# A change to a kernel

A Trainium2 kernel in raw Bass. Each change is traced through the code before it is run; then its result is given, and at the end why.

## The inputs

The reference program's inputs, by name, type and shape:

~~~text
x: float32 [8, 128, 256]
ctx_2048: float32 [8, 128, 256]
mask_BxS2_bk0: bool [8, 128]
g_xattn: float32 [4]
g_ffn: float32 [4]
L0_xattn_Wq: float32 [256, 256]
L0_xattn_Wk: float32 [256, 256]
L0_xattn_Wv: float32 [256, 256]
L0_ffn_w_gate: float32 [1024, 256]
L0_ffn_w_up: float32 [1024, 256]
L0_ffn_w_down: float32 [256, 1024]
L1_xattn_ln_w: float32 [256]
L1_xattn_ln_b: float32 [256]
L1_xattn_wq: float32 [2048, 256]
L1_xattn_wq_scale: float32 []
L1_xattn_q_in_scale: float32 [256]
L1_xattn_wqx: float32 [2048, 256]
L1_xattn_wqx_scale: float32 []
L1_xattn_qx_in_scale: float32 [256]
L1_xattn_wk: float32 [1024, 256]
L1_xattn_wk_scale: float32 []
L1_xattn_k_in_scale: float32 [256]
L1_xattn_wv: float32 [1024, 256]
L1_xattn_wv_scale: float32 []
L1_xattn_v_in_scale: float32 [256]
L1_xattn_w_kv_x: float32 [2048, 256]
L1_xattn_qln_w: float32 [128]
L1_xattn_qln_b: float32 [128]
L1_xattn_kln_w: float32 [128]
L1_xattn_kln_b: float32 [128]
L1_xattn_qxln_w: float32 [128]
L1_xattn_qxln_b: float32 [128]
L1_xattn_kxln_w: float32 [128]
L1_xattn_kxln_b: float32 [128]
L1_xattn_wproj: float32 [256, 4096]
L1_xattn_proj_w_scale: float32 []
L1_xattn_proj_in_scale: float32 []
L1_xattn_proj_smooth: float32 [4096]
L1_ffn_ln1_w: float32 [256]
L1_ffn_ln2_w: float32 [256]
L1_ffn_Wq: float32 [256, 256]
L1_ffn_Wk: float32 [256, 256]
L1_ffn_Wv: float32 [256, 256]
L1_ffn_Wo: float32 [256, 256]
L1_ffn_A: float32 [256, 16]
L1_ffn_B: float32 [16, 1024]
L1_ffn_W_in_base: float32 [1024, 256]
L1_ffn_W_up_base: float32 [1024, 256]
L1_ffn_W_down: float32 [256, 1024]
L2_xattn_Wq: float32 [256, 256]
L2_xattn_bq: float32 [256]
L2_xattn_Wkv: float32 [256, 512]
L2_xattn_bkv: float32 [512]
L2_xattn_Wp: float32 [256, 256]
L2_xattn_bp: float32 [256]
L2_ffn_gate_w: float32 [256, 8]
L2_ffn_w1: float32 [8, 256, 128]
L2_ffn_b1: float32 [8, 128]
L2_ffn_w2: float32 [8, 128, 256]
L2_ffn_b2: float32 [8, 256]
L2_ffn_shared_w1: float32 [256, 256]
L2_ffn_shared_b1: float32 [256]
L2_ffn_shared_w2: float32 [256, 256]
L2_ffn_shared_b2: float32 [256]
L3_ffn_SU_ug: float32 [256]
L3_ffn_SU_dp: float32 [1024]
L3_ffn_Wscale_ug: float32 [2048]
L3_ffn_Wscale_dp: float32 [256]
L3_ffn_W_up: float32 [1024, 256]
L3_ffn_W_gate: float32 [1024, 256]
L3_ffn_W_down: float32 [256, 1024]
~~~

## The kernel

This version passes the check below. Parts that the changes do not touch are left out, as marked.

~~~python
from contextlib import ExitStack
import concourse.bass as bass
from concourse import mybir
ALU = mybir.AluOpType
ACT = mybir.ActivationFunctionType
AX = mybir.AxisListType
F32 = mybir.dt.float32
BF16 = mybir.dt.bfloat16
U8 = mybir.dt.uint8
U16 = mybir.dt.uint16
P = 128
NB = 8
D = 256
KC = D // P
G = 2
STEPS = NB // G
FF = 1024
FC = FF // P
MAGIC = 1.5 * 2.0 ** 23
NEG = -1.0e30
class Flag:
    def __init__(self, sem, per=1):
        self.sem, self.per, self.base = sem, per, 0
    def at(self, i, g, k=0):
        return self.nth(i, G * k + g)
    def nth(self, i, n):
        return i * (G * self.per) + (self.base + n + 1)
class StepFlag(Flag):
    def at(self, i, k=0):
        return i * self.per + (self.base + k + 1)
class Chain:
    def __init__(self, eng, sem):
        self.eng, self.sem, self.n = eng, sem, 0
    def link(self, ins):
        ins.then_inc(self.sem, 1)
        self.n += 1
        self.eng.wait_ge(self.sem, self.n)
    def mark(self, ins):
        ins.then_inc(self.sem, 1)
        self.n += 1
        return self.n
    def wait(self, n):
        self.eng.wait_ge(self.sem, n)
    def restart(self):
        if self.n:
            self.eng.wait_ge(self.sem, self.n)
            self.eng.sem_clear(self.sem)
            self.n = 0
def program(nc, t, out, layers=8):
    with ExitStack() as ctx:
        def sb(name, shape, dt=F32):
            return ctx.enter_context(nc.sbuf_tensor(name, shape, dt))
        def sem(name):
            return ctx.enter_context(nc.semaphore(name))
        def flag(name, per=1):
# ... lines 56 to 61 stand in the diff
        stats = sb("stats", [P, G, 6])
        moments = sb("moments", [P, G, 2])
        rstd = sb("rstd", [P, G, 1])
        small = sb("small", [P, G, 112])
        eps5 = sb("eps5", [P, 1])
        minus_half = sb("minus_half", [P, 96])
        ident = sb("ident", [P, P])
        ident_b = sb("ident_b", [P, P], BF16)
# ... lines 70 to 73 left out
        root = sb("root", [P, 2, 64])
        ctxT = sb("ctxT", [P, G, KC, P])
        PS = ctx.enter_context(nc.psum_tensor("PS", [P, NB, 512], F32))
        def bank(g, n):
            return PS[:, 4 * g + n, :]
        def banks(g, n):
            return PS[:, 4 * g + n:4 * g + n + 2, :].rearrange("p a b -> p (a b)")
        work = sb("work", [P, G, 6144])
# ... lines 82 to 84 left out
        def view(tile, at, *shape, dt=F32):
            n = 1
            for s in shape:
                n *= s
            words = n * (2 if dt in (BF16, U16) else 4) // 4
            v = tile[:, at:at + words]
            if dt != F32:
                v = v.bitcast(dt)
            names = ["a", "b", "c", "d", "e"][:len(shape)]
            if len(shape) > 1:
                v = v.rearrange(f"p ({' '.join(names)}) -> p {' '.join(names)}", **dict(zip(names, shape)))
            return v, at + words
# ... lines 97 to 103 left out
        prepared = sem("prepared")
        PREPARED = {3: 1, 4: 2, 7: 3}
        out_stored = sem("out_stored")
        ctx_in = [sem(f"ctx_in{g}") for g in range(G)]
        ctx_read = [sem(f"ctx_read{g}") for g in range(G)]
        ctx_base = [0]
        def ctx_loaded(eng, i, g):
            eng.wait_ge(ctx_in[g], i * 16 + 16 * (ctx_base[0] + 1))
        stats_ready = flag("stats_ready")
        rstd_ready = flag("rstd_ready")
        xn_ready = flag("xn_ready")
        xnT_done = flag("xnT_done")
        xT_ready = flag("xT_ready")
# ... lines 117 to 121 left out
        def norm_stats(ch, i, units=range(G)):
            for u in units:
                ch.link(nc.vector.bn_stats(stats[:, u % G, :], X[:, i * G + u, :]))
                nc.vector.bn_aggr(moments[:, u % G, :], stats[:, u % G, :]).then_inc(stats_ready.sem, 1)
        def norm_vector(dve, ch, i, again=None):
            norm_stats(ch, i)
            for g in range(G):
                b = i * G + g
                dve.wait_ge(rstd_ready.sem, rstd_ready.at(i, g))
# ... lines 131 to 135 left out
                else:
                    normed.then_inc(xn_ready.sem, 1)
        def norm_gpsimd(pool, ch, i, units=range(G)):
            for u in units:
                g = u % G
                pool.wait_ge(stats_ready.sem, stats_ready.nth(i, u))
                ch.link(nc.gpsimd.tensor_tensor(rstd[:, g, :], moments[:, g, 1:2], eps5[:], ALU.add))
                nc.gpsimd.tensor_tensor(rstd[:, g, :], rstd[:, g, :], minus_half[:, 0:1],
                                        ALU.pow).then_inc(rstd_ready.sem, 1)
        def norm_tensor(pe, i):
            for g in range(G):
                pe.wait_ge(xn_ready.sem, xn_ready.at(i, g))
                for k in range(KC):
                    last = nc.tensor.transpose(bank(g, 0)[:, k * P:(k + 1) * P], xn[:, g, k * P:(k + 1) * P], ident[:])
                last.then_inc(xnT_done.sem, 1)
        def norm_scalar(act, i):
            for g in range(G):
                act.wait_ge(xnT_done.sem, xnT_done.at(i, g))
                nc.scalar.copy(xT[:, :, g, :], bank(g, 0)[:, 0:D].rearrange("p (k t) -> p k t", k=KC)).then_inc(xT_ready.sem, 1)
# ... lines 155 to 178 left out
        wA_q, n_ = view(early, 0, KC, D)
        wA_kv, n_ = view(early, n_, KC, 2 * D)
        A_ = [{} for _ in range(G)]
        A_qkn = []
        for g in range(G):
            w, n_ = work[:, g, :], 0
# ... lines 185 to 187 left out
            A_[g]["qT"], n_ = view(w, n_, TA, P)
# ... lines 189 to 192 left out
        A_res = sb("A_res", [P, D])
        LOADS[0] += [(wA_q, "A_q"), (wA_kv, "A_kv")]
        def A_prepare(dve, ch):
            for g in range(G):
                ch.link(nc.vector.memset(A_[g]["v1"].rearrange("p h d -> p (h d)"), 0.0))
# ... lines 198 to 212 stand in the diff
        A_read = flag("A_read")
        A_read.base = 1
        PREP = (6, 7)
        def ctx_sync(sp, i):
            for g in range(G):
                sp.wait_ge(ctx_read[g], i + (ctx_base[0] + 1))
                sp.dma_start(ctxT[:, g], t["ctxT"][:, :, i * G + g, :]).then_inc(ctx_in[g], 16)
        def A_pipeline(eng, ch, first, slot):
            first(ch)
            if ch:
                ch.restart()
            with eng.Fori(0, STEPS - 1) as i:
                for u in range(G):
                    slot(ch, i, u, 2)
                if ch:
                    ch.restart()
            slot(ch, STEPS - 1, 0, 1)
            slot(ch, STEPS - 1, 1, 0)
        def A_tensor(pe):
            def turn_x(i, u):
                pe.wait_ge(xn_ready.sem, xn_ready.nth(i, u))
                for k in range(KC):
                    last = nc.tensor.transpose(PS[:, PREP[0], k * P:(k + 1) * P], xn[:, u % G, k * P:(k + 1) * P], ident[:])
                last.then_inc(xnT_done.sem, 1)
            def projections(i, u):
# ... lines 238 to 243 left out
                last.then_inc(ctx_read[g], 1)
                pe.wait_ge(xT_ready.sem, xT_ready.nth(i, u))
                for k in range(KC):
                    last = nc.tensor.matmul(PS[:, PREP[0], 0:D], xT[:, k, g, :], wA_q[:, k, :], start=k == 0, stop=k == KC - 1)
                last.then_inc(A_qkv.sem, 1)
            def turn(i, u, n):
                if n == 0:
                    pe.wait_ge(A_normed.sem, A_normed.nth(i, u))
# ... lines 252 to 259 left out
            def scores(i, u, half):
# ... lines 261 to 264 left out
                for j in range(4):
                    if r:
                        pe.wait_ge(A_exp.sem, A_exp.nth(i, 4 * r - 4 + j))
# ... lines 268 to 271 left out
                    last.then_inc(A_scores.sem, 1)
            def weigh(i, u, half):
# ... lines 274 to 276 left out
                for j in range(4):
                    pe.wait_ge(A_exp.sem, A_exp.nth(i, 4 * r + j))
# ... lines 279 to 281 left out
                last.then_inc(A_pv.sem, 1)
# ... lines 283 to 287 left out
            def first(ch):
                turn_x(0, 0)
                projections(0, 0)
                turn(0, 0, 0)
                turn(0, 0, 1)
# ... lines 293 to 313 left out
        def A_scalar(act, ch):
            def feature_major(i, u):
                act.wait_ge(xnT_done.sem, xnT_done.nth(i, u))
                nc.scalar.copy(xT[:, :, u % G, :], PS[:, PREP[0], 0:D].rearrange("p (k t) -> p k t", k=KC)).then_inc(xT_ready.sem, 1)
            def squares(i, u):
                g = u % G
                act.wait_ge(A_qkv.sem, A_qkv.nth(i, u))
                nc.scalar.activation(A_[g]["sq"][:, 0, :], PS[:, PREP[0], 0:D], ACT.Square)
                nc.scalar.activation(A_[g]["sq"][:, 1, :], PS[:, PREP[1], 0:D], ACT.Square).then_inc(A_sq.sem, 1)
                nc.scalar.copy(A_[g]["v1"][:, :, 0:DA], PS[:, PREP[1], D:2 * D].rearrange("p (h d) -> p h d", h=HA)).then_inc(A_vs.sem, 1)
# ... lines 324 to 327 left out
            def exps(i, u, half):
# ... lines 329 to 335 left out
            def first(ch):
                feature_major(0, 0)
                squares(0, 0)
                turned(0, 0)
                act.wait_ge(const_in, 64)
                nc.scalar.activation(gates[:], gates[:], ACT.Tanh).then_inc(gates_ready, 1)
# ... lines 342 to 360 left out
        def A_vector(dve, ch):
# ... lines 362 to 376 left out
                nc.vector.tensor_copy(A_[u % G][("qT", "kT")[n]][:, 4:8, :].rearrange("p a b -> p (a b)"),
                                      PS[:, PREP[1], :]).then_inc(A_turned_dve.sem, 1)
# ... lines 379 to 391 left out
            def first(ch):
                dve.sem_inc(A_read.sem, 1)
                norm_stats(ch, 0)
                for u in range(G):
                    normed_batch(dve, 0, u)
                normed(ch, 0, 0)
                turned(0, 0, 0)
                turned(0, 0, 1)
                dve.wait_ge(const_in, 64)
                dve.wait_ge(gates_ready, 1)
# ... lines 402 to 425 left out
        n_ = WPROJ
# ... lines 427 to 432 left out
        n_ = 1536
# ... lines 434 to 466 left out
        def B_weight_sums(dve, ch):
            dve.wait_ge(weights_in[1], weights_sent[1])
            for n in range(3):
                last = nc.vector.tensor_reduce(B_wscale[:, 0, n:n + 1], wB[n].rearrange("p a b -> p (a b)"), AX.X, ALU.add,
                                               apply_absolute_value=True)
# ... lines 472 to 490 left out
        def B_tensor(pe):
            def turn_x(i, u):
                pe.wait_ge(xn_ready.sem, xn_ready.nth(i, u))
                for k in range(KC):
                    last = nc.tensor.transpose(PS[:, 0, k * P:(k + 1) * P], xn[:, u % G, k * P:(k + 1) * P], ident[:])
                last.then_inc(xnT_done.sem, 1)
# ... lines 497 to 512 left out
                            last = nc.tensor.matmul(PS[:, at + n, :], B_[g]["qT"][:, k, :], qB[w][:, k, n * 512:(n + 1) * 512],
                                                    start=k == 0, stop=k == KC - 1)
                last.then_inc(B_gateup.sem, 1)
            def first(ch):
                turn_x(0, 0)
                rotate_x(0, 0)
                gate_and_up(0, 0)
# ... lines 520 to 546 left out
        def B_scalar(act, ch):
            def x_T(i, u):
                act.wait_ge(xnT_done.sem, xnT_done.nth(i, u))
                nc.scalar.copy(xT[:, :, u % G, :], PS[:, 0, 0:D].rearrange("p (k t) -> p k t", k=KC)).then_inc(xT_ready.sem, 1)
# ... lines 551 to 553 left out
                nc.scalar.copy(B_[g]["qT"].rearrange("p a b -> p (a b)"), PS[:, 0, 0:P].bitcast(BF16)).then_inc(B_qT.sem, 1)
                act.wait_ge(B_gateup.sem, B_gateup.nth(i, u))
                nc.scalar.activation(B_[g]["silu"], two(B_GATE), ACT.Silu, scale=small[:, g, 4:5]).then_inc(B_silu.sem, 1)
            def first(ch):
                x_T(0, 0)
                silu(0, 0)
# ... lines 560 to 582 left out
        def B_vector(dve, ch):
# ... lines 584 to 606 left out
            def first(ch):
                norm_stats(ch, 0)
                for u in range(G):
                    normed_batch(dve, 0, u)
                quantise_x(ch, 0, 0)
                hidden(ch, 0, 0)
# ... lines 613 to 636 left out
        wC, n_ = {}, 0
# ... lines 638 to 808 left out
            def first(ch):
                norm_stats(ch, 0)
                again(ch, 0)
                twice_normed(ch, 0)
                for n in (2, 3, 0):
                    for g in range(G):
                        dve.wait_ge(xT_ready.sem, xT_ready.at(0, g))
                        activations(ch, g, n)
            C_pipeline(dve, ch, first, [(2, largest), (3, probabilities), (5, rounded), (0, normed_k), (0, normed_q)], extra)
        def C_gpsimd(pool, ch):
# ... lines 819 to 840 left out
            def first(ch):
                norm_gpsimd(pool, ch, 0)
                again(ch, 0)
            C_pipeline(pool, ch, first, [(0, deviations)], extra)
        def C_scalar(act, ch):
# ... lines 846 to 873 left out
            def k_T(ch, i, u):
                if brings_kv(u):
                    g, r = unit(u)
                    h = 4 * (r // 4) + 2
                    act.wait_ge(C_kturned.sem, C_kturned.nth(i, kv_at(u)))
                    nc.scalar.activation(flat(C_[g]["kT"]), PS[:, TBANK, :], ACT.Identity, scale=c_head[:, h:h + 1],
                                         bias=c_head[:, h + 1:h + 2]).then_inc(C_kT.sem, 1)
            def q_T(ch, i, u):
                g, r = unit(u)
                h = 4 * (r // 4)
                act.wait_ge(C_qturned.sem, C_qturned.nth(i, u))
                nc.scalar.activation(flat(C_[g]["qT"]), PS[:, TBANK, :], ACT.Identity, scale=c_head[:, h:h + 1],
                                     bias=c_head[:, h + 1:h + 2]).then_inc(C_qT.sem, 1)
            def exps(ch, i, u):
# ... lines 888 to 893 left out
            def p_T(ch, i, u):
                act.wait_ge(C_pturned.sem, C_pturned.nth(i, u))
                nc.scalar.copy(flat(C_[u % G]["pT"]), PS[:, PBANK, :]).then_inc(C_pT.sem, 1)
            def extra(ch, i, n):
# ... lines 898 to 901 left out
        def C_tensor(pe):
            def turn_x(i):
                for g in range(G):
                    pe.wait_ge(xn_ready.sem, xn_ready.at(i, g))
                    for k in range(KC):
                        at = (g * KC + k) * P
                        last = nc.tensor.transpose(PS[:, VBANK, at:at + P], xn[:, g, k * P:(k + 1) * P], ident[:])
                    last.then_inc(xnT_done.sem, 1)
# ... lines 910 to 953 left out
            def scores(ch, i, u):
# ... lines 955 to 960 left out
                    last = nc.tensor.matmul(PS[:, SBANK, h * P:(h + 1) * P], c["qT"][:, h, :], c["kT"][:, 2 * (r % 2) + h // 2, :],
                                            start=True, stop=True)
# ... lines 963 to 970 left out
            def weigh(ch, i, u):
# ... lines 972 to 991 left out
            def extra(ch, i, n):
# ... lines 993 to 1000 left out
        n_ = 0
# ... lines 1002 to 1008 left out
        n_ = 0
# ... lines 1010 to 1019 left out
        D_p, n_ = view(work[:, 0, :], 0, 4, 4, P)
        D_pT, n_ = view(work[:, 0, :], n_, 2, 4, P)
        D_aoT, n_ = view(work[:, 0, :], n_, KC, G * P)
        D_mod, n_ = view(work[:, 0, :], n_, D)
        D_prod, n_ = view(work[:, 0, :], n_, D)
        D_xb, n_ = view(work[:, 0, :], n_, G, D)
        D_raw, n_ = view(work[:, 1, :], 0, KC, G, P)
        D_oT, n_ = view(work[:, 1, :], n_, 4, G, P)
        D_qk, n_ = view(work[:, 1, :], n_, 2, 4, D)
        D_v, n_ = view(work[:, 1, :], n_, G, 16, 32)
        D_silu, n_ = view(spare, 0, 2, 2 * D)
        D_m, n_ = view(spare, n_, 2, 2 * D)
# ... lines 1032 to 1064 left out
        for engine in (1, 2, 3):
# ... lines 1066 to 1199 left out
        def D_tensor(pe):
            pair = lambda src, k: src[:, k].rearrange("p g t -> p (g t)")
            def body(ch, i, s):
# ... lines 1203 to 1242 left out
                if s is not None:
                    for g in range(G):
                        pe.wait_ge(xn_ready.sem, xn_ready.at(s, g))
# ... lines 1246 to 1248 left out
                        last.then_inc(xnT_done.sem, 1)
                if i is not None:
                    down(0)
                if s is not None:
                    pe.wait_ge(xT_ready.sem, xT_ready.at(s, G - 1))
# ... lines 1254 to 1265 left out
                def scores(u):
# ... lines 1267 to 1277 left out
                def turn(u):
# ... lines 1279 to 1284 left out
                def weigh(u):
# ... lines 1286 to 1318 left out
        HE, DE, TE = 16, 16, 8
        ROWS = 64
        n_ = LATE_4
        wE = {}
# ... lines 1323 to 1325 left out
        E_bias, n_ = view(late, n_, 4 * D)
        LOADS[4].append((E_bias, "E_bias"))
        LATE_5 = n_
        E_kT, _ = view(early, 0, TE, NB * P, dt=BF16)
        E_vs = sb("E_vs", [P, 2, D])
        E_v, _ = view(work[:, 0, :], 4096, NB, D)
        E_vq, _ = view(work[:, 1, :], 5120, NB, D, dt=BF16)
        E_ = [{} for _ in range(G)]
        for g in range(G):
            w, n_ = work[:, g, :], 0
            E_[g]["stack"], n_ = view(w, n_, HE, 4, DE, dt=BF16)
            E_[g]["qT"], n_ = view(w, n_, TE, P, dt=BF16)
            E_[g]["t"], n_ = view(w, n_, D)
            E_[g]["u"], n_ = view(w, n_, D)
            E_[g]["e"], n_ = view(w, n_, 1024)
# ... lines 1341 to 1352 stand in the diff
        E_outread = flag("E_outread")
        E_qstack = flag("E_qstack")
        E_qturned = flag("E_qturned")
        E_qTs = flag("E_qTs")
        E_scores = flag("E_scores", HE)
        E_max = flag("E_max", HE)
        E_exp = flag("E_exp", HE)
        E_pb = flag("E_pb", HE)
        E_pturned = flag("E_pturned", HE)
        E_pT = flag("E_pT", HE)
        E_pv = flag("E_pv", HE)
# ... lines 1364 to 1367 left out
        WEIGHT_USERS.add((4, 4))
        heads16 = lambda v: v.rearrange("p (h d) -> p h d", h=16)
        over_d = lambda v: v.unsqueeze(2).broadcast_to([P, HE, DE])
        def E_before_sync(sp):
            with sp.Fori(0, STEPS) as i:
# ... lines 1373 to 1438 stand in the diff
        E_X, E_Q, E_STACK, E_OT, E_PROJ = 14, 16, 30, 36, 38
        def piece(n):
            g = n % G
            return (n - g if n - g in (E_X, E_Q, E_STACK, E_OT, E_PROJ) else None), g
        def E_slots(ch, i, slots, stages):
            for n in slots:
                what, g = piece(n)
                if last_step(i) and what in (E_X, E_Q, E_STACK):
# ... lines 1447 to 1452 left out
        def E_pipeline(eng, ch, first, stages):
            first(ch)
            E_slots(ch, 0, range(0, E_DEPTH), stages)
            if ch:
                ch.restart()
            with eng.Fori(0, STEPS - 1) as i:
                E_slots(ch, i, range(E_DEPTH, E_UNITS + E_DEPTH), stages)
                if ch:
# ... lines 1461 to 1483 stand in the diff
                    pe.wait_ge(E_qTs.sem, E_qTs.nth(i, g + G * (u // E_UNITS)))
                if u >= G:
                    pe.wait_ge(E_exp.sem, E_exp.nth(i, u - G))
                r = slice(ROWS * (h % 2), ROWS * (h % 2) + ROWS)
                for n in range(2):
                    last = nc.tensor.matmul(bank(g, 2 + n), E_[g]["qT"][r, h // 2, :], E_kT[r, h // 2, n * 512:(n + 1) * 512],
                                            start=True, stop=True)
                last.then_inc(E_scores.sem, 1)
            def turn(ch, i, u):
                g = u % G
                pe.wait_ge(E_pb.sem, E_pb.nth(i, u))
                if u >= G:
                    pe.wait_ge(E_pT.sem, E_pT.nth(i, u - G))
# ... lines 1497 to 1501 left out
                elif not last_step(i):
                    read = {E_X: xT_ready, E_Q: E_qread, E_STACK: E_qTs, None: None}[what]
                    if read:
                        pe.wait_ge(read.sem, read.at(i + 1, g))
                for b in range(NB):
                    last = nc.tensor.transpose(bank(g, 1).bitcast(BF16)[:, b * P:(b + 1) * P], E_[g]["pb"][:, b * P:(b + 1) * P], ident_b[:])
# ... lines 1508 to 1513 stand in the diff
                for b in range(NB):
                    last = nc.tensor.matmul(bank(g, 0)[:, h * DE:(h + 1) * DE], E_[g]["pT"][:, b, :], E_vq[:, b, h * DE:(h + 1) * DE],
                                            start=b == 0, stop=b == NB - 1)
                last.then_inc(E_pv.sem, 1)
            def extra(ch, i, n, what, g):
                if what is None:
                    return
# ... lines 1521 to 1531 stand in the diff
                        last = nc.tensor.transpose(bank(g, 1)[:, k * P:(k + 1) * P], E_[g]["t"][:, k * P:(k + 1) * P], ident[:])
                    last.then_inc(E_oturned.sem, 1)
                if what == E_PROJ:
                    pe.wait_ge(E_oTs.sem, E_oTs.at(i, g))
# ... lines 1536 to 1559 stand in the diff
                if u >= G:
                    act.wait_ge(E_pb.sem, E_pb.nth(i, u - G))
                nc.scalar.activation(E_[g]["e"], banks(g, 2), ACT.Exp, scale=small[:, g, h:h + 1],
# ... lines 1563 to 1611 stand in the diff
                                        5.541263545158426, ALU.mult, ALU.add).then_inc(E_max.sem, 1)
            def whole(ch, i, u):
                h, g = head_of(u), u % G
# ... lines 1615 to 1621 stand in the diff
                if what == E_PROJ:
                    dve.wait_ge(E_out.sem, E_out.at(i, g))
                    nc.vector.tensor_tensor(E_[g]["u"], bank(g, 1)[:, 0:D], E_bias[:, 3 * D:4 * D], ALU.add).then_inc(E_outread.sem, 1)
# ... lines 1625 to 1655 stand in the diff
        n_ = LATE_5
        wF = {}
        for name, a, w in (("gate", KC, NE), ("w1", KC, NE * P), ("w2", NE, D), ("sw1", KC, D), ("sw2", KC, D)):
            wF[name], n_ = view(late, n_, a, w)
            LOADS[5].append((wF[name], "F_" + name))
# ... lines 1661 to 1666 left out
        F_h, _ = view(work[:, 0, :], 0, 10, D)
# ... lines 1668 to 1685 left out
        def F_vector(dve, ch, i):
# ... lines 1687 to 1704 left out
            for g in range(G):
# ... lines 1706 to 1714 left out
                nc.vector.scalar_tensor_tensor(lo[g], one[g], s, lo[g], ALU.mult, ALU.add).then_inc(F_gates.sem, 1)
# ... lines 1716 to 1731 left out
        def F_scalar(act, ch, i):
# ... lines 1733 to 1742 left out
            for g in range(G):
                act.wait_ge(F_gturned.sem, F_gturned.at(i, g))
                nc.scalar.copy(F_[g]["gT"][0:NE, :], bank(g, 1)[0:NE, 0:P]).then_inc(F_gTs.sem, 1)
        HIDDEN = [bank(0, 2), bank(0, 3), bank(1, 2), bank(1, 3)]
        def F_tensor(pe, i):
            norm_tensor(pe, i)
            for g in range(G):
                pe.wait_ge(xT_ready.sem, xT_ready.at(i, g))
# ... lines 1751 to 1763 left out
            for g in range(G):
                pe.wait_ge(F_gates.sem, F_gates.at(i, g))
                nc.tensor.transpose(bank(g, 1)[0:NE, 0:P], small[:, g, 0:8], ident[:]).then_inc(F_gturned.sem, 1)
# ... lines 1767 to 1786 left out
        G_on, n_ = view(work[:, 0, :], 4096, NB, P)
        G_off, n_ = view(work[:, 0, :], n_, NB, P)
# ... lines 1789 to 1843 left out
                nc.scalar.copy(G_[g]["pT"], bank(g, 1)[:, 0:P]).then_inc(G_pT.sem, 1)
# ... lines 1845 to 1858 left out
                nc.tensor.matmul(bank(g, 2)[:, 0:D], G_[g]["pT"], G_[g]["v"], start=True, stop=True).then_inc(G_o.sem, 1)
        SUB.append((G_sync, G_tensor, G_scalar, B_gpsimd, G_vector))
        n_ = LATE_7
# ... lines 1862 to 1865 left out
        H_row, n_ = view(late, n_, D)
# ... lines 1867 to 1872 left out
        H_rT, n_ = view(work[:, 0, :], 0, KC, D)
        H_silu, n_ = view(work[:, 0, :], n_, 2, 2 * D)
        H_h, n_ = view(work[:, 0, :], n_, FC, D)
        H_t, n_ = view(work[:, 0, :], n_, G, D)
        H_h2, n_ = view(work[:, 1, :], 0, FC, D)
        H_yT, n_ = view(work[:, 1, :], n_, FC, D)
# ... lines 1879 to 1966 left out
        def H_tensor(pe):
            def body(ch, i, s):
                def gate_and_up(c):
                    for bank_, name, done in ((H_GATE, "gate", H_gates), (H_UP, "up", H_ups)):
                        if c >= 2:
                            read = H_silus if name == "gate" else H_chunks
# ... lines 1973 to 2121 left out
def lay_out(i):
# ... lines 2123 to 2132 left out
    kv = np.concatenate([a["L0_xattn_Wk"], a["L0_xattn_Wv"]])
# ... lines 2134 to 2197 left out
~~~

## The check

Each version is built for the chip and then run in the instruction-level simulator with its race detector on. The run must end, and the outputs must be finite and agree with the reference within bounds. A version can fail by a data race, a semaphore race, a deadlock, NaN or inf, wrong values, a read of memory that it has not written, or a refusal by the build. The simulator fills memory that was never written with NaN and refuses most reads of bytes that still belong to an earlier tile.

## Change 1, to the kernel above

~~~diff
--- before.py
+++ after.py
@@ -56,6 +56,10 @@
             return Flag(sem(name), per)
         def step_flag(name, per=1):
             return StepFlag(sem(name), per)
+        def follow(earlier, per=1):
+            f = Flag(earlier.sem, per)
+            f.base = earlier.base + NB * earlier.per
+            return f
         X = sb("X", [P, NB, D])
         xn = sb("xn", [P, G, D])
         xT = sb("xT", [P, KC, G, P])
@@ -198,15 +202,15 @@
                 ch.mark(nc.vector.memset(A_[g]["v1"][:, :, DA:DA + 1], 1.0))
                 ch.mark(nc.vector.memset(A_qkn[g].rearrange("p t j r -> p (t j r)"), 0.0))
         BEFORE[0, 4] = A_prepare
-        A_qkv = flag("A_qkv")
-        A_sq = flag("A_sq")
-        A_vs = flag("A_vs")
-        A_normed = flag("A_normed")
+        A_qkv = flag("A_qkv_E_kt")
+        A_sq = flag("A_sq_E_kvread")
+        A_vs = flag("A_vs_E_khi")
+        A_normed = flag("A_normed_E_ku")
         A_turned = flag("A_turned", 4)
         A_turned_act = flag("A_turned_act", 2)
         A_turned_dve = flag("A_turned_dve", 2)
-        A_scores = flag("A_scores", 8)
-        A_exp = flag("A_exp", 8)
+        A_scores = flag("A_scores_E_vsummed", 8)
+        A_exp = flag("A_exp_E_kmid", 8)
         A_pv = flag("A_pv", 2)
         A_oTs = flag("A_oTs", 2)
         A_o = flag("A_o", 2)
@@ -1341,12 +1345,23 @@
             E_[g]["pb"], n_ = view(w, n_, 1024, dt=BF16)
             E_[g]["pT"], n_ = view(w, n_, NB, P, dt=BF16)
             E_[g]["oT"], n_ = view(w, n_, KC, P)
+            k_, at_ = E_[g]["e"], 0
+            E_[g]["kstack"], at_ = view(k_, at_, HE, 4, DE, dt=BF16)
+            E_[g]["kt"], at_ = view(k_, at_, D)
+            E_[g]["ku"], at_ = view(k_, at_, D)
         assert n_ <= 4096
+        E_vsum, n_ = view(work[:, 1, :], 4096, D)
+        ones_b, n_ = view(work[:, 1, :], n_, P, dt=BF16)
         E_kv = flag("E_kv")
+        E_kvread = follow(A_sq)
+        E_kt = follow(A_qkv)
+        E_khi = follow(A_vs)
+        E_ku = follow(A_normed)
+        E_kmid = follow(A_exp)
+        E_vsummed = follow(A_scores)
         E_kstack = flag("E_kstack")
         E_kturned = flag("E_kturned")
         E_kTs = flag("E_kTs")
-        E_vmax = sem("E_vmax")
         E_vall = sem("E_vall")
         E_q = flag("E_q")
         E_qread = flag("E_qread")
@@ -1373,66 +1388,125 @@
                 ctx_sync(sp, i)
             ctx_base[0] += STEPS
         def E_before_tensor(pe, ch):
+            def project_kv(b):
+                g = b % G
+                ctx_loaded(pe, b // G, g)
+                if b >= G:
+                    pe.wait_ge(E_kvread.sem, E_kvread.nth(0, b - G))
+                for k in range(KC):
+                    last = nc.tensor.matmul(bank(g, 0), ctxT[:, g, k, :], wE["kv"][:, k, :], start=k == 0, stop=k == KC - 1)
+                last.then_inc(E_kv.sem, 1)
+            def turn_kstack(b):
+                g = b % G
+                pe.wait_ge(E_kstack.sem, E_kstack.nth(0, b))
+                if b >= G:
+                    pe.wait_ge(E_kTs.sem, E_kTs.nth(0, b - G))
+                for tt in range(TE):
+                    last = nc.tensor.transpose(bank(g, 2).bitcast(BF16)[:, tt * P:(tt + 1) * P],
+                                               E_[g]["kstack"][:, 2 * tt:2 * tt + 2].rearrange("p a b c -> p (a b c)"), ident_b[:])
+                last.then_inc(E_kturned.sem, 1)
             pe.wait_ge(x_done.sem, 4 * NB)
-            with pe.Fori(0, STEPS) as i:
-                for g in range(G):
-                    ctx_loaded(pe, i, g)
-                    for k in range(KC):
-                        last = nc.tensor.matmul(bank(g, 0), ctxT[:, g, k, :], wE["kv"][:, k, :], start=k == 0, stop=k == KC - 1)
-                    last.then_inc(E_kv.sem, 1)
-                for g in range(G):
-                    pe.wait_ge(E_kstack.sem, E_kstack.at(i, g))
-                    for tt in range(TE):
-                        last = nc.tensor.transpose(bank(g, 1).bitcast(BF16)[:, tt * P:(tt + 1) * P],
-                                                   E_[g]["stack"][:, 2 * tt:2 * tt + 2].rearrange("p a b c -> p (a b c)"), ident_b[:])
-                        if tt == 0:
-                            last.then_inc(ctx_read[g], 1)
-                    last.then_inc(E_kturned.sem, 1)
-            pe.wait_ge(prepared, PREPARED[4])
+            for b in range(NB + G):
+                if b < NB:
+                    project_kv(b)
+                if b >= G:
+                    turn_kstack(b - G)
+                if b == 1:
+                    for g in range(G):
+                        E_turn_x(pe, 0, g)
+                if b == 2:
+                    for g in range(G):
+                        E_project_q(pe, 0, g)
+                if b in (4, 5):
+                    E_turn_stack(pe, 0, b - 4)
+            pe.wait_ge(E_kTs.sem, E_kTs.nth(0, NB - 1))
         def E_before_scalar(act, ch):
-            with act.Fori(0, STEPS) as i:
-                for g in range(G):
-                    b = i * G + g
-                    act.wait_ge(E_kturned.sem, E_kturned.at(i, g))
-                    nc.scalar.copy(E_kT.rearrange("p t (b k) -> p t b k", b=NB)[:, :, b, :],
-                                   bank(g, 1).bitcast(BF16).rearrange("p (t k) -> p t k", t=TE)).then_inc(E_kTs.sem, 1)
+            def high(b):
+                g = b % G
+                act.wait_ge(E_kt.sem, E_kt.nth(0, b))
+                if b >= G:
+                    act.wait_ge(E_kturned.sem, E_kturned.nth(0, b - G))
+                nc.scalar.copy(E_[g]["kstack"][:, :, 0, :], heads16(E_[g]["kt"])).then_inc(E_khi.sem, 1)
+            def middle(b):
+                g = b % G
+                act.wait_ge(E_ku.sem, E_ku.nth(0, b))
+                nc.scalar.copy(E_[g]["kstack"][:, :, 1, :], heads16(E_[g]["ku"])).then_inc(E_kmid.sem, 1)
+            def k_T(b):
+                g = b % G
+                act.wait_ge(E_kturned.sem, E_kturned.nth(0, b))
+                nc.scalar.copy(E_kT.rearrange("p t (b k) -> p t b k", b=NB)[:, :, b, :],
+                               bank(g, 2).bitcast(BF16).rearrange("p (t k) -> p t k", t=TE)).then_inc(E_kTs.sem, 1)
+            for b in range(NB + G):
+                if b < NB:
+                    high(b)
+                if b >= G:
+                    k_T(b - G)
+                if 0 <= b - 1 < NB:
+                    middle(b - 1)
+                if b == 0:
+                    for g in range(G):
+                        E_x_T(act, 0, g)
+                if b in (4, 5):
+                    E_q_T(act, 0, b - 4)
         def step_of(ch, x, s, r):
             ch.link(nc.vector.tensor_reduce(s, heads16(x), AX.X, ALU.max, apply_absolute_value=True))
             ch.link(nc.vector.tensor_scalar(s, s, 1.0 / 127, 1e-8, ALU.mult, ALU.max))
             ch.link(nc.vector.reciprocal(r, s))
         def E_before_vector(dve, ch):
-            for g in range(G):
-                ch.mark(nc.vector.memset(E_[g]["stack"].rearrange("p a b c -> p (a b c)"), 0.0))
+            def rounded_k(b):
+                g = b % G
+                e = E_[g]
+                dve.wait_ge(E_kv.sem, E_kv.nth(0, b))
+                nc.vector.tensor_tensor(E_v[:, b, :], bank(g, 0)[:, D:2 * D], E_bias[:, 2 * D:3 * D], ALU.add).then_inc(ctx_read[g], 1)
+                read = nc.vector.tensor_tensor(e["kt"], bank(g, 0)[:, 0:D], E_bias[:, D:2 * D], ALU.add)
+                read.then_inc(E_kvread.sem, 1)
+                dve.wait_ge(E_kvread.sem, E_kvread.nth(0, b))
+                s, r = root[:, g, 0:16], root[:, g, 16:32]
+                step_of(ch, e["kt"], s, r)
+                ch.link(nc.vector.tensor_tensor(heads16(e["kt"]), heads16(e["kt"]), over_d(r), ALU.mult))
+                ch.link(nc.vector.tensor_scalar(e["kt"], e["kt"], MAGIC, MAGIC, ALU.add, ALU.subtract))
+                nc.vector.tensor_tensor(heads16(e["kt"]), heads16(e["kt"]), over_d(s), ALU.mult).then_inc(E_kt.sem, 1)
+            def less_high(b):
+                e = E_[b % G]
+                dve.wait_ge(E_khi.sem, E_khi.nth(0, b))
+                nc.vector.tensor_tensor(heads16(e["ku"]), heads16(e["kt"]), e["kstack"][:, :, 0, :], ALU.subtract).then_inc(E_ku.sem, 1)
+            def less_middle(b):
+                e = E_[b % G]
+                dve.wait_ge(E_kmid.sem, E_kmid.nth(0, b))
+                nc.vector.tensor_tensor(e["kstack"][:, :, 2, :], heads16(e["ku"]), e["kstack"][:, :, 1, :], ALU.subtract).then_inc(E_kstack.sem, 1)
+            for g in range(G):
+                ch.mark(nc.vector.memset(E_[g]["kstack"][:, :, 3, :], 0.0))
+                ch.mark(nc.vector.memset(E_[g]["stack"][:, :, 3, :], 0.0))
+            ch.mark(nc.vector.memset(ones_b, 1.0))
             ch.restart()
-            with dve.Fori(0, STEPS) as i:
-                for g in range(G):
-                    b = i * G + g
-                    e = E_[g]
-                    dve.wait_ge(E_kv.sem, E_kv.at(i, g))
-                    nc.vector.tensor_tensor(E_v[:, b, :], bank(g, 0)[:, D:2 * D], E_bias[:, 2 * D:3 * D], ALU.add)
-                    ch.link(nc.vector.tensor_tensor(e["t"], bank(g, 0)[:, 0:D], E_bias[:, D:2 * D], ALU.add))
-                    s, r = small[:, g, 0:16], small[:, g, 16:32]
-                    step_of(ch, e["t"], s, r)
-                    ch.link(nc.vector.tensor_tensor(heads16(e["t"]), heads16(e["t"]), over_d(r), ALU.mult))
-                    ch.link(nc.vector.tensor_scalar(e["t"], e["t"], MAGIC, MAGIC, ALU.add, ALU.subtract))
-                    ch.link(nc.vector.tensor_tensor(heads16(e["t"]), heads16(e["t"]), over_d(s), ALU.mult))
-                    ch.link(nc.vector.tensor_copy(e["stack"][:, :, 0, :], heads16(e["t"])))
-                    ch.link(nc.vector.tensor_tensor(heads16(e["u"]), heads16(e["t"]), e["stack"][:, :, 0, :], ALU.subtract))
-                    ch.link(nc.vector.tensor_copy(e["stack"][:, :, 1, :], heads16(e["u"])))
-                    nc.vector.tensor_tensor(e["stack"][:, :, 2, :], heads16(e["u"]), e["stack"][:, :, 1, :], ALU.subtract).then_inc(E_kstack.sem, 1)
-                for g in range(G):
-                    dve.wait_ge(E_kTs.sem, E_kTs.at(i, g))
-                    ch.link(nc.vector.memset(E_[g]["stack"][:, 0, 3, :], 0.0))
-                ch.restart()
-            vm = E_vs[:, 1, :]
-            nc.vector.tensor_reduce(vm, E_v.rearrange("p b d -> p d b"), AX.X, ALU.max, apply_absolute_value=True).then_inc(E_vmax, 1)
+            norm_stats(ch, 0)
+            for b in range(NB + G):
+                if b < NB:
+                    rounded_k(b)
+                if b >= G:
+                    less_middle(b - G)
+                if 0 <= b - 1 < NB:
+                    less_high(b - 1)
+                if b == 0:
+                    E_normed_x(dve, 0)
+                if b == 2:
+                    for g in range(G):
+                        E_read_q(dve, 0, g)
+                if b in (3, 4):
+                    E_quantised_q(dve, ch, 0, b - 3)
+                    E_switch(ch, 0, b - 3)
+        def E_values(dve, ch):
             dve.wait_ge(E_vall, 1)
             ch.link(nc.vector.tensor_scalar(E_vs[:, 0, :], E_vs[:, 0, :], 1.0 / 127, 1e-8, ALU.mult, ALU.max))
             ch.link(nc.vector.reciprocal(E_vs[:, 1, :], E_vs[:, 0, :]))
             ch.link(nc.vector.tensor_tensor(E_v, E_v, E_vs[:, 1, :].unsqueeze(1).broadcast_to([P, NB, D]), ALU.mult))
             nc.vector.tensor_scalar(E_vq, E_v, MAGIC, MAGIC, ALU.add, ALU.subtract).then_inc(prepared, 1)
         def E_before_gpsimd(pool, ch):
-            pool.wait_ge(E_vmax, 1)
+            norm_gpsimd(pool, ch, 0)
+            ch.link(nc.gpsimd.memset(E_vs[:, 1, :], 0.0))
+            for b in range(NB):
+                pool.wait_ge(E_kvread.sem, E_kvread.nth(0, b))
+                ch.link(nc.gpsimd.tensor_tensor(E_vs[:, 1, :], E_vs[:, 1, :], E_v[:, b, :], ALU.abs_max))
             nc.gpsimd.partition_all_reduce(E_vs[:, 0, :], E_vs[:, 1, :], P, bass.bass_isa.ReduceOp.max).then_inc(E_vall, 1)
         BEFORE.update({(4, 0): E_before_sync, (4, 1): E_before_tensor, (4, 2): E_before_scalar, (4, 3): E_before_gpsimd, (4, 4): E_before_vector})
         E_UNITS, E_DEPTH = HE * G, 8
@@ -1461,23 +1535,23 @@
                     ch.restart()
             E_slots(ch, STEPS - 1, range(E_DEPTH, E_UNITS + E_DEPTH), stages)
         head_of = lambda u: (u % E_UNITS) // G
+        def E_turn_x(pe, i, g):
+            pe.wait_ge(xn_ready.sem, xn_ready.at(i, g))
+            for k in range(KC):
+                last = nc.tensor.transpose(bank(g, 1)[:, k * P:(k + 1) * P], xn[:, g, k * P:(k + 1) * P], ident[:])
+            last.then_inc(xnT_done.sem, 1)
+        def E_project_q(pe, i, g):
+            pe.wait_ge(xT_ready.sem, xT_ready.at(i, g))
+            for k in range(KC):
+                last = nc.tensor.matmul(bank(g, 1)[:, 0:D], xT[:, k, g, :], wE["q"][:, k, :], start=k == 0, stop=k == KC - 1)
+            last.then_inc(E_q.sem, 1)
+        def E_turn_stack(pe, i, g):
+            pe.wait_ge(E_qstack.sem, E_qstack.at(i, g))
+            for tt in range(TE):
+                last = nc.tensor.transpose(bank(g, 1).bitcast(BF16)[:, tt * P:(tt + 1) * P],
+                                           E_[g]["stack"][:, 2 * tt:2 * tt + 2].rearrange("p a b c -> p (a b c)"), ident_b[:])
+            last.then_inc(E_qturned.sem, 1)
         def E_tensor(pe):
-            def turn_x(i, g):
-                pe.wait_ge(xn_ready.sem, xn_ready.at(i, g))
-                for k in range(KC):
-                    last = nc.tensor.transpose(bank(g, 1)[:, k * P:(k + 1) * P], xn[:, g, k * P:(k + 1) * P], ident[:])
-                last.then_inc(xnT_done.sem, 1)
-            def project_q(i, g):
-                pe.wait_ge(xT_ready.sem, xT_ready.at(i, g))
-                for k in range(KC):
-                    last = nc.tensor.matmul(bank(g, 1)[:, 0:D], xT[:, k, g, :], wE["q"][:, k, :], start=k == 0, stop=k == KC - 1)
-                last.then_inc(E_q.sem, 1)
-            def turn_stack(i, g):
-                pe.wait_ge(E_qstack.sem, E_qstack.at(i, g))
-                for tt in range(TE):
-                    last = nc.tensor.transpose(bank(g, 1).bitcast(BF16)[:, tt * P:(tt + 1) * P],
-                                               E_[g]["stack"][:, 2 * tt:2 * tt + 2].rearrange("p a b c -> p (a b c)"), ident_b[:])
-                last.then_inc(E_qturned.sem, 1)
             def scores(ch, i, u):
                 h, g = head_of(u), u % G
                 if h == 0:
@@ -1508,6 +1582,13 @@
                 last.then_inc(E_pturned.sem, 1)
             def weigh(ch, i, u):
                 h, g = head_of(u), u % G
+                if u == 0:
+                    pe.wait_ge(prepared, PREPARED[4])
+                    for b in range(NB):
+                        last = nc.tensor.matmul(bank(1, 0)[:, D:2 * D], ones_b, E_vq[:, b, :], start=b == 0, stop=b == NB - 1)
+                    last.then_inc(E_vsummed.sem, 1)
+                if u == 1:
+                    pe.wait_ge(E_vsummed.sem, E_vsummed.nth(0, 1))
                 pe.wait_ge(E_pT.sem, E_pT.nth(i, u))
                 if u >= E_UNITS and h == 0:
                     pe.wait_ge(E_o.sem, E_o.at(i, g))
@@ -1521,11 +1602,11 @@
                 if not (last_step(i) and n - 4 >= E_UNITS):
                     pe.wait_ge(E_pT.sem, E_pT.nth(i, n - 4))
                 if what == E_X:
-                    turn_x(i + 1, g)
+                    E_turn_x(pe, i + 1, g)
                 if what == E_Q:
-                    project_q(i + 1, g)
+                    E_project_q(pe, i + 1, g)
                 if what == E_STACK:
-                    turn_stack(i + 1, g)
+                    E_turn_stack(pe, i + 1, g)
                 if what == E_OT:
                     pe.wait_ge(E_o.sem, E_o.at(i, g))
                     for k in range(KC):
@@ -1536,24 +1617,20 @@
                     for k in range(KC):
                         last = nc.tensor.matmul(bank(g, 1)[:, 0:D], E_[g]["oT"][:, k, :], wE["p"][:, k, :], start=k == 0, stop=k == KC - 1)
                     last.then_inc(E_out.sem, 1)
-            def first(ch):
-                for part in (turn_x, project_q, turn_stack):
-                    for g in range(G):
-                        part(0, g)
-            E_pipeline(pe, None, first, [(None, extra), (0, scores), (2, turn), (3, weigh)])
+            E_pipeline(pe, None, lambda ch: None, [(None, extra), (0, scores), (2, turn), (3, weigh)])
+        def E_x_T(act, i, g):
+            act.wait_ge(xnT_done.sem, xnT_done.at(i, g))
+            nc.scalar.copy(xT[:, :, g, :], bank(g, 1)[:, 0:D].rearrange("p (k t) -> p k t", k=KC)).then_inc(xT_ready.sem, 1)
+        def E_q_T(act, i, g):
+            act.wait_ge(E_qturned.sem, E_qturned.at(i, g))
+            nc.scalar.copy(E_[g]["qT"].rearrange("p a b -> p (a b)"), bank(g, 1).bitcast(BF16)).then_inc(E_qTs.sem, 1)
         def E_scalar(act, ch):
-            def x_T(i, g):
-                act.wait_ge(xnT_done.sem, xnT_done.at(i, g))
-                nc.scalar.copy(xT[:, :, g, :], bank(g, 1)[:, 0:D].rearrange("p (k t) -> p k t", k=KC)).then_inc(xT_ready.sem, 1)
-            def q_T(i, g):
-                act.wait_ge(E_qturned.sem, E_qturned.at(i, g))
-                nc.scalar.copy(E_[g]["qT"].rearrange("p a b -> p (a b)"), bank(g, 1).bitcast(BF16)).then_inc(E_qTs.sem, 1)
             def p_T(ch, i, u):
                 g = u % G
                 act.wait_ge(E_pturned.sem, E_pturned.nth(i, u))
                 if u >= G:
                     act.wait_ge(E_pv.sem, E_pv.nth(i, u - G))
-                nc.scalar.copy(E_[g]["pT"].rearrange("p a b -> p (a b)"), bank(g, 1).bitcast(BF16)).then_inc(E_pT.sem, 1)
+                nc.scalar.copy(E_[g]["pT"].rearrange("p a b -> p (a b)").bitcast(F32), bank(g, 1)).then_inc(E_pT.sem, 1)
             def exps(ch, i, u):
                 h, g = head_of(u), u % G
                 act.wait_ge(E_max.sem, E_max.nth(i, u))
@@ -1563,49 +1640,45 @@
                                      bias=small[:, g, 48 + h:49 + h], accum_out=small[:, g, 64 + h:65 + h]).then_inc(E_exp.sem, 1)
             def extra(ch, i, n, what, g):
                 if what == E_X:
-                    x_T(i + 1, g)
+                    E_x_T(act, i + 1, g)
                 if what == E_STACK:
                     act.wait_ge(E_scores.sem, E_scores.nth(i, E_UNITS - G + g))
-                    q_T(i + 1, g)
+                    E_q_T(act, i + 1, g)
                 if what == E_OT:
                     act.wait_ge(E_oturned.sem, E_oturned.at(i, g))
                     nc.scalar.copy(E_[g]["oT"].rearrange("p a b -> p (a b)"), bank(g, 1)[:, 0:D]).then_inc(E_oTs.sem, 1)
-            def first(ch):
-                for part in (x_T, q_T):
-                    for g in range(G):
-                        part(0, g)
-            E_pipeline(act, ch, first, [(2, exps), (3, p_T), (None, extra)])
+            E_pipeline(act, ch, lambda ch: None, [(2, exps), (3, p_T), (None, extra)])
         def E_gpsimd(pool, ch):
             def extra(ch, i, n, what, g):
                 if n == E_DEPTH and not last_step(i):
                     norm_gpsimd(pool, ch, i + 1)
-            E_pipeline(pool, ch, lambda ch: norm_gpsimd(pool, ch, 0), [(None, extra)])
+            E_pipeline(pool, ch, lambda ch: None, [(None, extra)])
+        def E_normed_x(dve, i):
+            for g in range(G):
+                dve.wait_ge(rstd_ready.sem, rstd_ready.at(i, g))
+                nc.vector.tensor_scalar(xn[:, g, :], X[:, i * G + g, :], moments[:, g, 0:1], rstd[:, g, :],
+                                        ALU.subtract, ALU.mult).then_inc(xn_ready.sem, 1)
+        def E_read_q(dve, i, g):
+            dve.wait_ge(E_q.sem, E_q.at(i, g))
+            nc.vector.tensor_tensor(E_[g]["t"], bank(g, 1)[:, 0:D], E_bias[:, 0:D], ALU.add).then_inc(E_qread.sem, 1)
+        def E_quantised_q(dve, ch, i, g):
+            e = E_[g]
+            dve.wait_ge(E_qread.sem, E_qread.at(i, g))
+            ch.link(nc.vector.tensor_scalar(e["t"], e["t"], DE ** -0.5, None, ALU.mult))
+            s, r = small[:, g, 96:112], small[:, g, 16:32]
+            step_of(ch, e["t"], s, r)
+            ch.link(nc.vector.tensor_tensor(heads16(e["u"]), heads16(e["t"]), over_d(r), ALU.mult))
+            for part in range(3):
+                last = nc.vector.tensor_scalar(e["stack"][:, :, part, :], heads16(e["u"]), MAGIC, MAGIC, ALU.add, ALU.subtract)
+            last.then_inc(E_qstack.sem, 1)
+        def E_switch(ch, i, g):
+            ch.mark(nc.vector.tensor_copy(small[:, g, 0:16], small[:, g, 96:112]))
+            ch.link(nc.vector.tensor_scalar(small[:, g, 32:48], small[:, g, 96:112], -1.0, None, ALU.mult))
         def E_vector(dve, ch):
-            def normed_x(i):
-                for g in range(G):
-                    dve.wait_ge(rstd_ready.sem, rstd_ready.at(i, g))
-                    nc.vector.tensor_scalar(xn[:, g, :], X[:, i * G + g, :], moments[:, g, 0:1], rstd[:, g, :],
-                                            ALU.subtract, ALU.mult).then_inc(xn_ready.sem, 1)
-            def read_q(i, g):
-                dve.wait_ge(E_q.sem, E_q.at(i, g))
-                nc.vector.tensor_tensor(E_[g]["t"], bank(g, 1)[:, 0:D], E_bias[:, 0:D], ALU.add).then_inc(E_qread.sem, 1)
-            def quantised_q(ch, i, g):
-                e = E_[g]
-                dve.wait_ge(E_qread.sem, E_qread.at(i, g))
-                ch.link(nc.vector.tensor_scalar(e["t"], e["t"], DE ** -0.5, None, ALU.mult))
-                s, r = small[:, g, 96:112], small[:, g, 16:32]
-                step_of(ch, e["t"], s, r)
-                ch.link(nc.vector.tensor_tensor(heads16(e["u"]), heads16(e["t"]), over_d(r), ALU.mult))
-                for part in range(3):
-                    last = nc.vector.tensor_scalar(e["stack"][:, :, part, :], heads16(e["u"]), MAGIC, MAGIC, ALU.add, ALU.subtract)
-                last.then_inc(E_qstack.sem, 1)
-            def switch(ch, i, g):
-                ch.mark(nc.vector.tensor_copy(small[:, g, 0:16], small[:, g, 96:112]))
-                ch.link(nc.vector.tensor_scalar(small[:, g, 32:48], small[:, g, 96:112], -1.0, None, ALU.mult))
             def maximum(ch, i, u):
                 h, g = head_of(u), u % G
                 if u >= E_UNITS and h == 0:
-                    switch(ch, i, g)
+                    E_switch(ch, i, g)
                 dve.wait_ge(E_scores.sem, E_scores.nth(i, u))
                 ch.link(nc.vector.tensor_reduce(small[:, g, 80:81], banks(g, 2), AX.X, ALU.max))
                 nc.vector.tensor_scalar(small[:, g, 48 + h:49 + h], small[:, g, 80:81], small[:, g, 32 + h:33 + h],
@@ -1615,7 +1688,7 @@
                 dve.wait_ge(E_exp.sem, E_exp.nth(i, u))
                 if u >= G:
                     dve.wait_ge(E_pturned.sem, E_pturned.nth(i, u - G))
-                nc.vector.tensor_scalar(E_[g]["pb"], E_[g]["e"], MAGIC, MAGIC, ALU.add, ALU.subtract).then_inc(E_pb.sem, 1)
+                nc.vector.tensor_scalar(E_[g]["pb"], E_[g]["e"], MAGIC, MAGIC - 1.0, ALU.add, ALU.subtract).then_inc(E_pb.sem, 1)
                 if h == HE - 1:
                     ch.link(nc.vector.reciprocal(small[:, g, 16:32], small[:, g, 64:80]))
             def reads(ch, i, n, what, g):
@@ -1625,31 +1698,29 @@
                     dve.wait_ge(E_outread.sem, E_outread.at(i, g))
                     add_to_x(dve, ch, i * G + g, E_[g]["u"], gates[:, 0, 2:3])
                 if what == E_Q:
-                    read_q(i + 1, g)
+                    E_read_q(dve, i + 1, g)
+                if n == G:
+                    E_values(dve, ch)
+                if n == G + 1:
+                    dve.wait_ge(E_vsummed.sem, E_vsummed.nth(0, 0))
+                    nc.vector.tensor_copy(E_vsum, bank(1, 0)[:, D:2 * D]).then_inc(E_vsummed.sem, 1)
             def extra(ch, i, n, what, g):
                 if n in (E_UNITS + 2, E_UNITS + 3):
                     b = n - E_UNITS - 2
                     e = E_[b]
                     dve.wait_ge(E_pv.sem, E_pv.at(i, b, HE - 1))
-                    ch.link(nc.vector.tensor_tensor(heads16(e["t"]), heads16(bank(b, 0)[:, 0:D]), over_d(small[:, b, 16:32]), ALU.mult))
+                    ch.link(nc.vector.tensor_tensor(e["t"], bank(b, 0)[:, 0:D], E_vsum, ALU.subtract))
+                    ch.link(nc.vector.tensor_tensor(heads16(e["t"]), heads16(e["t"]), over_d(small[:, b, 16:32]), ALU.mult))
                     nc.vector.tensor_tensor(e["t"], e["t"], E_vs[:, 0, :], ALU.mult).then_inc(E_o.sem, 1)
                 if last_step(i):
                     return
                 if n == E_DEPTH:
                     norm_stats(ch, i + 1)
                 if n == E_DEPTH + 2:
-                    normed_x(i + 1)
+                    E_normed_x(dve, i + 1)
                 if n in (E_Q + 3, E_Q + 6):
-                    quantised_q(ch, i + 1, (n - E_Q) // 3 - 1)
-            def first(ch):
-                norm_stats(ch, 0)
-                normed_x(0)
-                for g in range(G):
-                    read_q(0, g)
-                for g in range(G):
-                    quantised_q(ch, 0, g)
-                    switch(ch, 0, g)
-            E_pipeline(dve, ch, first, [(None, reads), (2, whole), (None, extra), (0, maximum)])
+                    E_quantised_q(dve, ch, i + 1, (n - E_Q) // 3 - 1)
+            E_pipeline(dve, ch, lambda ch: None, [(None, reads), (2, whole), (None, extra), (0, maximum)])
         LOOPS[4] = (None, E_tensor, E_scalar, E_gpsimd, E_vector)
         SUB.append((None, None, None, None, None))
         NE = 8
~~~

### Trace

1. The diff in order.
   - `follow` is new. It makes a Flag on an earlier flag's semaphore with base `earlier.base + NB * earlier.per`.
   - A_qkv, A_sq, A_vs, A_normed, A_scores and A_exp are renamed semaphores.
   - New views: kstack, kt and ku inside `e`, E_vsum and ones_b at 4096 of `work[:, 1]`. E_vmax is dropped.
   - E_before_tensor/scalar/vector/gpsimd become unrolled loops with lagged stages on banks 4g, 4g+1 and 4g+2. They include the first step's x and q work. `ctx_read` is now raised by VectorE.
   - E_values moves into the main pipeline.
   - The q helpers are hoisted. `first` becomes empty on all engines.
   - `weigh` gains a column-sum matmul into `bank(1, 0)[:, D:2*D]` and a wait at u == 1. `p_T` copies as F32. `whole` subtracts MAGIC - 1.0. `reads` gains n == G and n == G + 1. `extra` subtracts E_vsum.

2. Bases. A_qkv, A_sq, A_vs and A_normed have per 1, so 4 steps x 2 give 8 increments, and the base is 8. A_scores and A_exp have per 8, so 4 x 16 = 64 and the base is 64. Thus `E_vsummed.nth(0, 0)` is 65, `nth(0, 1)` is 66, and E_kmid starts at 65. Later per 1 counts, such as `E_kt.nth(0, 7)` = 16, fit eight increments. No layer A count reaches them early.

3. Space in `e`. kstack is 16*4*16 = 1024 bf16 = 512 words; kt and ku add 256 each, so 1024 exactly. E_vsum takes 4096..4352 and ones_b (128 bf16 = 64 words) ends at 4416, below E_vq at 5120 (8*256 bf16 = 1024 words, ending at 6144). No overlap. kstack plane 3 is memset to zero, planes 0, 1 and 2 are written by high, middle and less_middle, and stack plane 3 is memset while E_quantised_q writes 0..2. Every byte the transposes read is written.

4. Does the preamble run without a cycle? Trip b = 0: PE project_kv(0); VectorE rounded_k(0), then E_normed_x(0), which needs rstd from `norm_gpsimd(pool, ch, 0)`, the first GpSimd work; ScalarE high(0), then E_x_T, which needs PE's E_turn_x at b = 1. Trip b = 2: PE project_kv(2) needs kvread(0), done; turn_kstack(0) needs VectorE's less_middle(0) at b = 2, which needs middle(0) on ScalarE at b = 1, which needs less_high(0) on VectorE at b = 1. rounded_k(2), ahead of less_middle(0), needs only project_kv(2), which PE issued before turn_kstack(0). Trip b = 4: E_turn_stack(0) needs the qstack that VectorE makes at b = 3; E_q_T follows on ScalarE at b = 4. Trips 8 and 9 only drain. No cycle here.

5. Reuse in the preamble. Does rounded_k(2) overwrite kt while high(0) reads it? less_high(0) at b = 1 waited E_khi(0), so it does not. high(2) overwrites plane 0 after `E_kturned.nth(0, 0)`, which follows less_middle(0). Bank 4g is rewritten after kvread(b - 2), raised by the later of two VectorE reads. The Trainium skill's vector page says a same-engine read-after-write needs a semaphore: `dve.wait_ge(E_kvread.sem, ...)` precedes the kt reads. Closed.

6. Operands. `E_[g]["pT"].bitcast(F32)` is 512 words, as is `bank(g, 1)`; the raw words hold pairs of small integers in bf16, and an fp32 pass-through copy keeps them while the pairs are normal fp32 values. That is what `MAGIC - 1.0` serves: each p becomes p + 1, at least 1, so no word is a subnormal. Then sum (p + 1)v - sum v is the wanted product, and `E_vsum` is that second sum. GpSimd reads only SBUF (E_vs, E_v).

7. Slot lags in the main pipeline. The body of E_slots is left out, so the lag is read from its callers. PE `extra` at slot n waits `E_pT.nth(i, n - 4)` before writing bank(g, 1). If `extra` comes first and turn handles u = n - 2, the latest same-parity unit already turned is n - 4, which matches. Likewise VectorE's `extra` at n = 34 waits for pv of unit 30, which weigh with u = n - 3 issues at slot 33, and PE at E_OT = 36 waits E_o. So a stage `(d, f)` acts on u = n - d, and stages run in listed order.

8. Prologue, slots 0 to 7, i = 0. VectorE runs reads, whole, extra, maximum.
   - n = 0, 1: maximum(0), maximum(1).
   - n = 2: reads calls E_values. It waits E_vall, which GpSimd gives after all eight `E_kvread` counts, all past. It raises `prepared`. Then whole(0) gives E_pb(0), and maximum(2).
   - n = 3: reads first executes `dve.wait_ge(E_vsummed.sem, E_vsummed.nth(0, 0))`, that is, 65. Only after it comes whole(1), which raises E_pb(1).

9. PE runs extra, scores, turn, weigh.
   - Slots 0, 1: scores(0), scores(1).
   - Slot 2: scores(2) waits exp(0); turn(0) waits E_pb(0), given at VectorE's n = 2.
   - Slot 3: scores(3) waits exp(1), which ScalarE makes from E_max(1). Then turn(1) executes `pe.wait_ge(E_pb.sem, E_pb.nth(i, u))` with u = 1. Only after it comes weigh(0), whose `if u == 0` block raises E_vsummed to 65.

10. Can anything else raise E_vsummed to 65? Its semaphore is that of A_scores, left at 64 by layer A; the only E increments are this matmul's and the VectorE copy after the wait. Can E_pb(1) come from elsewhere? Only whole raises E_pb, on VectorE, after the blocked wait. So PE turn(1) waits for VectorE whole(1), VectorE's reads at n = 3 waits for PE weigh(0), and weigh(0) stands behind turn(1) in PE's queue. This is a cycle.

11. Does the finding hang on the hidden lag? Let the lags be L2 for whole and turn and L3 for weigh. Before n = 3 VectorE has produced pb up to unit 2 - L2. Before weigh(0), PE passes turn up to unit L3 - L2. Freedom needs L3 <= 2, against the written 3; scaling the lags by G makes it worse. Another order of the stages within a slot, such as weigh ahead of turn, would break it, and the listed order together with step 7 speaks against that.

12. Remaining places. The u == 1 wait for 66 protects bank 4's second half from a matmul beside the VectorE read: weigh(1) writes `bank(1, 0)`, so it orders that collision. In weigh(0) the output of the matmuls with `pT` is bank 0 and does not touch bank 4. Both are sound but lie beyond the stall.

13. Weighing: the preamble, bases, views and operands close. The cycle of step 10 involves no timing and is met on every schedule in the first slots of layer E, before any output of that layer. The forecast is a deadlock between TensorE's wait on E_pb and VectorE's wait on E_vsummed. The remaining doubt is the unprinted body of E_slots.

Verdict before the run: it deadlocks (chance of passing: 10 in 100).

### Result

The version was refused by the build.

~~~text
AssertionError: tensor_tensor on nc.gpsimd: abs_max with in0 dt.float32, in1 dt.float32 and out dt.float32 has no Pool-engine datapath: with a floating-point out the Pool engine runs only pow, or add, subtract and mult on floating-point inputs (neuron-cc: NCC_IBIR766 "the Pool engine only supports pow/add/subtract/mult for float TensorTensor", or NCC_IXCG966 / NCC_IXCG083 when in0 is a 32- or 64-bit integer); use nc.vector.tensor_tensor
  line 2158, in program: @block.gpsimd
  line 2170, in _: run(pool, pool_order, 3)
  line 2136, in run: BEFORE[n, which](eng, ch)
  line 1509, in E_before_gpsimd: ch.link(nc.gpsimd.tensor_tensor(E_vs[:, 1, :], E_vs[:, 1, :], E_v[:, b, :], ALU.abs_max))
~~~

## Trying a fix

The message refuses `ALU.abs_max` in a GpSimd `tensor_tensor` whose operands are all float32; only pow, add, subtract and mult are allowed there. The change moved the running maximum of `E_v` into `E_before_gpsimd`. A repair must form it on VectorE, where the kernel before the change reduced with `apply_absolute_value=True`, and signal GpSimd. One reduction after the unrolled trips suffices: `rounded_k(7)` has already waited the eighth `E_kvread`, and `E_vmax` orders the partition reduction. The build stopped before the cycle of step 10 could show: at n = 3 VectorE waits for 65 before `whole(1)`, while TensorE needs that unit before `weigh(0)`. Moving the copy to n = `G + 2` = 4 lets `whole(1)` run first and still precedes the wait for 66.

~~~diff
--- before.py
+++ after.py
@@ -1363,4 +1363,5 @@
         E_kturned = flag("E_kturned")
         E_kTs = flag("E_kTs")
+        E_vmax = sem("E_vmax")
         E_vall = sem("E_vall")
         E_q = flag("E_q")
@@ -1496,4 +1497,6 @@
                     E_quantised_q(dve, ch, 0, b - 3)
                     E_switch(ch, 0, b - 3)
+            nc.vector.tensor_reduce(E_vs[:, 1, :], E_v.rearrange("p b d -> p d b"), AX.X, ALU.max,
+                                    apply_absolute_value=True).then_inc(E_vmax, 1)
         def E_values(dve, ch):
             dve.wait_ge(E_vall, 1)
@@ -1504,8 +1507,5 @@
         def E_before_gpsimd(pool, ch):
             norm_gpsimd(pool, ch, 0)
-            ch.link(nc.gpsimd.memset(E_vs[:, 1, :], 0.0))
-            for b in range(NB):
-                pool.wait_ge(E_kvread.sem, E_kvread.nth(0, b))
-                ch.link(nc.gpsimd.tensor_tensor(E_vs[:, 1, :], E_vs[:, 1, :], E_v[:, b, :], ALU.abs_max))
+            pool.wait_ge(E_vmax, 1)
             nc.gpsimd.partition_all_reduce(E_vs[:, 0, :], E_vs[:, 1, :], P, bass.bass_isa.ReduceOp.max).then_inc(E_vall, 1)
         BEFORE.update({(4, 0): E_before_sync, (4, 1): E_before_tensor, (4, 2): E_before_scalar, (4, 3): E_before_gpsimd, (4, 4): E_before_vector})
@@ -1702,5 +1702,5 @@
                 if n == G:
                     E_values(dve, ch)
-                if n == G + 1:
+                if n == G + 2:
                     dve.wait_ge(E_vsummed.sem, E_vsummed.nth(0, 0))
                     nc.vector.tensor_copy(E_vsum, bank(1, 0)[:, D:2 * D]).then_inc(E_vsummed.sem, 1)
~~~

The refused operation is gone, and the reduction uses a form that already built. `E_vmax` restores only the semaphore that the change dropped, so the total equals that of the passing kernel. At n = 4 VectorE waits for `weigh(0)`, which needs only `whole(1)` from n = 3; `weigh(1)` then finds 66 within reach. Remaining risks are the shared semaphores, the float32 copy of bf16 pairs, and the hidden body of `E_slots`. These weigh less than the two closed faults. Chance of passing: 77 in 100.

The patched version failed with a data race.

~~~text
RaceCondition: Single-core race (core 0)
WRITE(work) without proper synchronization with prior op READ(work) which is DVE instruction #1806, but this WRITE is only synchronized with DVE instructions through #1804.
Prior Instruction I-9541 : DVE TensorTensor wait:S[A_vs_E_khi]>=9 out=[dt.float32@work_set+2304:[[12288, 128], [1, 256]]] in=[dt.float32@work_set+2048:[[12288, 128], [1, 256]], dt.bfloat16@work_set+3072:[[24576, 128], [64, 16], [1, 16]]] op=AluOpType.subtract  update:S[A_normed_E_ku]++1
Current Instruction I-9544 : DVE TensorTensor out=[dt.float32@work_set+2048:[[12288, 128], [1, 256]]] in=[dt.float32@PS_set:[[4096, 128], [1, 256]], dt.float32@late_set+8448:[[24576, 128], [1, 256]]] op=AluOpType.add  update:S[A_sq_E_kvread]++1
~~~

### A second try, on top of the first

The first try's build fault is gone, and the simulator now reports a race that the refusal hid. The prior DVE instruction is `less_high(0)`: after waiting for 9 it reads `kt` at 2048 and `kstack` at bfloat16 offset 3072, and writes `ku` at 2304. The current one is the bias add of `rounded_k(2)`, which overwrites that `kt`. Parity makes units 0 and 2 share the view. `rounded_k(2)` waits only for `E_kv`, and VectorE is synchronised only through #1804, before read #1806. Step 5 relied on `E_khi`, which covers ScalarE's read, not VectorE's own. The change created the gap by lagging `less_high`. The write needs `E_ku.nth(0, b - G)`. Later `ku` and `kstack` reuse is already ordered through `E_kturned` and `E_khi`; the final multiply's `root` reads, through `E_khi`.

~~~diff
--- before.py
+++ after.py
@@ -1459,4 +1459,6 @@
                 e = E_[g]
                 dve.wait_ge(E_kv.sem, E_kv.nth(0, b))
+                if b >= G:
+                    dve.wait_ge(E_ku.sem, E_ku.nth(0, b - G))
                 nc.vector.tensor_tensor(E_v[:, b, :], bank(g, 0)[:, D:2 * D], E_bias[:, 2 * D:3 * D], ALU.add).then_inc(ctx_read[g], 1)
                 read = nc.vector.tensor_tensor(e["kt"], bank(g, 0)[:, 0:D], E_bias[:, D:2 * D], ALU.add)
~~~

The increment of `less_high(b - G)` stands one trip earlier in VectorE's own queue, so the wait orders its read before the overwrite and cannot close a cycle. For b = 2 the count is 9; the next increment follows the wait. Printed reuse in the preamble is otherwise covered. What remains is the main pipeline, not reached by this run: `E_vsum`, the float32 copy, and the left-out slot body. These leave a moderate risk. Chance of passing: 77 in 100.

The patched version passed the check.

The run confirms the three repairs together, in the simulator and not on a chip. The race is cured for the check. The later copy was never run alone, so the predicted deadlock stays untested. GpSimd loses its running maximum beside the VectorE trips. The check asks for no other repair.

## Why change 1 failed

The build's rule decides the first fault: `abs_max` is not among the operations that the Pool engine runs in a `tensor_tensor` with a floating-point output. Both inputs and the output are float32 because `view` and `sb` default to `F32`. The GPSIMD page of the Trainium skill sends elementwise max to VectorE. Before the change, VectorE's `tensor_reduce` formed this maximum and GpSimd only reduced over partitions.

The second fault has its own rule: between a VectorE read and VectorE's later overwrite of the same bytes, the race detector wants a completed wait that shows, directly or through another engine, that the read has ended, or an explicit drain. Queue order alone did not satisfy it. Before the change, every step that read `t` stood in one `ch.link` chain and was awaited. The change gave the subtraction that reads `kt` an increment of `E_ku` in place of its link, and VectorE did not wait for that count, directly or through another engine, before `rounded_k(2)` overwrote `kt`.

On a chip. The build refuses this version, so no program exists and nothing reaches a chip.

The trace in hindsight. Step 6 went wrong. It closed the GpSimd operands with "GpSimd reads only SBUF (E_vs, E_v)": it checked the memory and never the operation against the dtype. Step 1 had not named `ALU.abs_max`, and step 13 repeated that operands close. The other printed GpSimd `tensor_tensor` calls use `ALU.add` and `ALU.pow`.

Step 5 also fell short. Its answer for `kt` holds for the read by `high(0)`, but "Closed." left out the read by `less_high(0)` on VectorE itself. The wait on `E_khi` stands before that read, so it cannot show that the read has ended. The first patched run stopped there. Step 13 repeated the error when it said that the preamble closes.

The deadlock of steps 8 to 11 was not run: the build stopped the failing version first, and every patched version already had `if n == G + 2:`. That move puts the `E_vsummed` wait after `whole(1)`, so `turn(1)` and `weigh(0)` can proceed. The pass fits the predicted cycle without proving it. The body of `E_slots` is left out, so the order of the stages within a slot, on which the cycle rests, is inferred.

To carry over. When a change moves an elementwise op onto GpSimd, check the ALU op together with the input and output dtypes, as well as the memory: by this build's message, a `tensor_tensor` with a float output on Pool allows only `pow`, or add, subtract and mult on floating-point inputs. When a change replaces a linked chain by lagged stages, list every reader of a reused buffer, the writing engine's own included, and find a wait before the overwrite that shows, directly or through other flags, that each read has ended.
